# A change to a kernel

A Trainium2 kernel in Tile for eight cores. Each change is traced through the code before it is run; then its result is given, and at the end why.

## The inputs

From the reference program:

~~~python
kernel_name = 'mk_prb_d1_jaxref_r4_2d4126'
~~~

The reference program's inputs, by name, type and shape, before any split over the cores:

~~~text
L0_attn_x: bfloat16 [8, 512, 256]
L0_attn_W_q: bfloat16 [256, 256]
L0_attn_b_q: bfloat16 [256]
L0_attn_W_k: bfloat16 [256, 256]
L0_attn_b_k: bfloat16 [256]
L0_attn_W_v: bfloat16 [256, 256]
L0_attn_b_v: bfloat16 [256]
L0_attn_W_o: bfloat16 [256, 256]
L0_attn_b_o: bfloat16 [256]
L0_attn_rel_k_table: bfloat16 [5, 16]
L0_attn_rel_v_table: bfloat16 [5, 16]
L0_ffn_W_r: bfloat16 [256, 256]
L0_ffn_W_k: bfloat16 [256, 256]
L0_ffn_W_v: bfloat16 [256, 256]
L0_ffn_mu_r: bfloat16 [256]
L0_ffn_mu_k: bfloat16 [256]
~~~

## The kernel

This version passes the check below.

~~~python
import math
import ml_dtypes
import numpy as np
import concourse.replica_groups as rg
from concourse import bass, mybir
from concourse.libnrt import PhysicalAddress
ET = mybir.EngineType
AF = mybir.ActivationFunctionType
ALU = mybir.AluOpType
BF = mybir.dt.bfloat16
F32 = mybir.dt.float32
NCORES = 8
NJ = 4
LIMIT = 41472.0
ORDER = """
warm bn0 ag0 mab sq0 bn1 rc0 ag1 xn0 sq1 tbl bcol rc1 tr0 xn1 eT0 tr1 ebc bn2 K0 eT1 ag2 Q0 bn3 vb K1 eK0 qA0
V0 ag3 eK1 qB0 Q1 rs2 eV0 D1 SC0 SC1 eQ1 E0 misc rvd xn3 D0 xn2 qf0 qA1 E1 tr2 emisc qB1 wtv xb3 R SC2 pdA1
eT2 xb2 SC3 E2 pdA0 Q2 M1 ewv ma0 dgA E3 eQ2 wtr M2 SC4 ewr peA K2 sQ0 E4 qA2 SC5 xb1 eK2 wtk pem E5 M0 V2 qB2
pdB0 SC6 ewk mm0 SC7 xd E6 AV0 AV1 pdB1 sk1 xmr1 E7 md0 SC8 xmr0 dgB E8 M4 SC9 M7 nr0 xmk0 rr00 rr01 E9 nm0
SC10 M5 M6 eV2 AV4 E10 AV5 AV2 xmk1 rr10 M9 rr11 sk0 gR peB SC11 sQ1 th0 ma1 kk10 th1 kk11 mm1 SC12 E11 ek1
gmm kk00 E12 M8 SC13 M3 gr1 ma2 kk01 E13 ma3 gtr SC14 ek0 M12 AV3 E14 md1 SC15 mm3 gr2 kv1 E15 SC16 nr1 M13
eF1 mm2 kv0 E16 nm1 ot0 SC17 eF0 xb0 AV8 E17 AV9 ifV AV10 eO0 M16 AV7 pz0 AV11 pj0 AV6 M17 yo0 md2 SC18 X0 nr2
SC19 nm2 E18 ot1 pz1 ot2 eO1 AV13 AV17 E19 eO2 AV18 pj1 pz2 pj2 yo1 AV14 yo2 AV15 X1 AV12 md30 X2 md31 AV19
nr30 AV16 nm30 nr31 ot30 pz3 nm31 eO30 ot31 pj30 eO31 pj31 yo3 X3
"""
NC_ = 128 + 8 + 2 + 2
def input_shard_spec():
    return {"L0_attn_x": (("core_a", "core_b", "hbm"), None, None)}
def _consts():
    c = np.zeros((128, NC_), np.float32)
    p = np.arange(128)
    c[p, p] = 1.0
    c[p, 128 + p // 16] = 1.0
    c[:, 136] = (p // 16) % 2 == 0
    c[:, 137] = (p // 16) % 2 == 1
    c[0, 138:140] = -1.0
    c[1, 138] = 1.0
    c[2, 139] = 1.0
    return c.astype(ml_dtypes.bfloat16)
def _mask():
    m = (np.arange(128) // 16) % 2 == 0
    return np.repeat(m[:, None], 512, axis=1).astype(ml_dtypes.bfloat16)
def _addr(arm, rank):
    base = arm.logical - arm.logical % NCORES
    return PhysicalAddress.from_phys(rg.logical_to_physical_core_id(base + rank, trn_type="TRN2"))
def kernel(tc, ins, outs):
    nc = tc.nc
    x, out = ins["L0_attn_x"], outs[0]
    W = {k: ins["L0_attn_W_" + k] for k in "qkvo"}
    B = {k: ins["L0_attn_b_" + k] for k in "qkvo"}
    FW = {k: ins["L0_ffn_W_" + k] for k in "rkv"}
    mu = {k: ins["L0_ffn_mu_" + k] for k in "rk"}
    rk, rv = ins["L0_attn_rel_k_table"], ins["L0_attn_rel_v_table"]
    cdram = nc.inline_tensor(_consts(), name="kconsts")
    mdram = nc.inline_tensor(_mask(), name="kmask")
    V, S, G, T = nc.vector, nc.scalar, nc.gpsimd, nc.tensor
    with (
        tc.sbuf_pool(name="sb", bufs=1) as sb,
        tc.psum_pool(name="pss", bufs=2) as pss,
        tc.psum_pool(name="pso", bufs=1) as pso,
        tc.psum_pool(name="psm", bufs=3) as psm,
        tc.manual_schedule(),
    ):
        def tl(shape, name, dt=BF):
            return sb.tile(shape, dt, name=name)
        def pm(shape, name, dt=F32):
            return psm.tile(shape, dt, name=name, tag="m")
        every = [tl([128, NCORES, 256], f"every{j}") for j in range(NJ)]
        Y = [tl([128, 256], f"y{j}") for j in range(NJ)]
        X = tl([128, 4, 256], "X")
        cst = tl([128, NC_], "cst")
        rows = tl([1, 2, 256], "rows")
        bvb, bob, rvb = tl([128, 256], "bvb"), tl([128, 256], "bob"), tl([128, 48], "rvb")
        rkrep = tl([5, 8, 16], "rkrep")
        w = {k: tl([128, 2, 256], "w" + k) for k in "qkvo"}
        fw = {k: tl([128, 2, 256], "fw" + k) for k in "rkv"}
        ident, b8, D = cst[:, 0:128], cst[:, 128:136], cst[0:5, 138:140]
        xv = x[0].rearrange("(j p) c -> p j c", p=128)
        def ld(e, t, src):
            e.dma_start(out=t, in_=src)
        def wsrc(a):
            return a[:, :].rearrange("(a p) d -> p a d", p=128)
        def row(e, i, src):
            ld(e, rows[:, i], src[:].unsqueeze(0))
        ones = tl([128, 512], "ones")
        bq = tl([128, 2, 128], "bq")
        V.memset(bq[:], 0.0)
        maskA = tl([128, 2, 256], "maskA")
        S.preload_act_table_set("sqrt_and_others")
        ld(nc.sync, X[:, 0], xv[:, 0])
        ld(nc.scalar, cst[:], cdram[:, :])
        ld(nc.sync, X[:, 1], xv[:, 1])
        ld(nc.sync, w["k"][:], wsrc(W["k"]))
        ld(nc.sync, w["q"][:], wsrc(W["q"]))
        ld(nc.sync, X[:, 2:4], xv[:, 2:4])
        ld(G, bq[0:1].rearrange("p a b -> p (a b)"), B["q"][:].unsqueeze(0))
        ld(nc.sync, w["v"][:], wsrc(W["v"]))
        ld(nc.sync, maskA[:].rearrange("p a b -> p (a b)"), mdram[:, :])
        ld(nc.sync, bvb[:], B["v"][:].unsqueeze(0).to_broadcast([128, 256]))
        ld(nc.sync, rvb[:], rv[0:3, :].rearrange("r d -> (r d)").unsqueeze(0).to_broadcast([128, 48]))
        ld(nc.sync, rkrep[:], rk[:, :].unsqueeze(1).to_broadcast([5, 8, 16]))
        row(nc.sync, 0, mu["r"])
        row(nc.sync, 1, mu["k"])
        ld(nc.sync, fw["r"][:], wsrc(FW["r"]))
        ld(nc.sync, fw["k"][:], wsrc(FW["k"]))
        ld(nc.sync, bob[:], B["o"][:].unsqueeze(0).to_broadcast([128, 256]))
        ld(nc.sync, fw["v"][:], wsrc(FW["v"]))
        wov = W["o"][:, :].rearrange("(t g r) d -> t r g d", t=2, g=2)
        for t in range(2):
            ld(nc.sync, w["o"][64 * t : 64 * t + 64], wov[t])
        with tc.collective(
            replica_groups=[list(range(NCORES))], shared_outs=[e[:] for e in every], sems=NJ
        ) as cc:
            xnT = tl([128, 2, 514], "xnT")
            KT = tl([128, 2, 514], "KT")
            QAB = tl([128, 2, 2, 512], "QAB")
            VV = tl([128, 4, 2, 16, 17], "VV")
            eps = tl([128, 1], "eps", F32)
            vb = tl([128, 16, 16], "vb")
            nhalf = tl([128, 2], "nhalf", F32)
            okm = tl([128, 2, 128], "okm", mybir.dt.uint16)
            rvd = tl([128, 2, 17], "rvd")
            OT = tl([128, 4, 2, 128], "OT")
            warm = tl([128, 512], "warm")
            V.memset(warm[:], 0.0)
            V.memset(ones[:], 1.0)
            V.memset(eps[:], 1e-5)
            G.memset(nhalf[:], -0.5)
            G.memset(xnT[:, :, 0:2], 0.0)
            G.memset(KT[:, :, 0:2], 0.0)
            G.memset(VV[:, :, 1, :, 16:17], 1.0)
            G.memset(VV[0:1, 0, 0], 0.0)
            G.memset(rvd[:, :, 16:17], 0.0)
            G.memset(okm[:], 1)
            G.memset(OT[:], 0.0)
            def warmup(n):
                ps = pss.tile([128, 2, 512], F32, name="pswarm", tag="s")
                for i in range(n):
                    T.matmul(ps[:, i % 2], lhsT=warm[:, 0:128], rhs=warm[:], start=True, stop=True, skip_group_check=True)
            st = tl([128, 4, 6], "st", F32)
            mv = tl([128, 4, 2], "mv", F32)
            ve = tl([128, 4], "ve", F32)
            rstd = tl([128, 4], "rstd", F32)
            nmr = tl([128, 4], "nmr", F32)
            xn = tl([128, 4, 256], "xn")
            def stats(j):
                V.bn_stats(st[:, j], X[:, j])
                V.bn_aggr(mv[:, j], st[:, j])
            def rs(j0, n):
                s = slice(j0, j0 + n)
                G.tensor_scalar(ve[:, s], mv[:, s, 1], 1e-5, None, ALU.add)
                G.tensor_tensor(rstd[:, s], ve[:, s], nhalf[:, 0:n], ALU.pow)
            def rs_act(j):
                S.activation(ve[:, j : j + 1], mv[:, j, 1:2], AF.Sqrt, bias=eps[:])
            def xnorm(j):
                V.tensor_scalar(xn[:, j], X[:, j], mv[:, j, 0:1], rstd[:, j : j + 1], ALU.subtract, ALU.mult)
            def xnorm_act(j):
                G.tensor_scalar(nmr[:, j : j + 1], mv[:, j, 0:1], rstd[:, j : j + 1], -1.0, ALU.mult, ALU.mult)
                S.activation(xn[:, j], X[:, j], AF.Identity, bias=nmr[:, j : j + 1], scale=rstd[:, j : j + 1])
            psT_ = {}
            def tr(j0, n):
                ps = psT_[j0] = pm([128, 2, n * 128], "psT", BF)
                for j in range(j0, j0 + n):
                    for c in range(2):
                        T.transpose(
                            ps[:, c, 128 * (j - j0) : 128 * (j - j0) + 128], xn[:, j, 128 * c : 128 * c + 128], ident
                        )
            def eT(j0, n):
                V.tensor_copy(xnT[:, :, 2 + 128 * j0 : 2 + 128 * (j0 + n)], psT_[j0][:])
            mAB = tl([128, 2], "mAB", F32)
            def qk_mm(nm, j0, n):
                biased = nm == "q" and j0 == 0
                qk_tile(nm, j0, n)
                ps = ps_[nm, j0]
                for t in range(2):
                    if biased:
                        T.matmul(
                            ps[:, t], lhsT=bq[:, t], rhs=ones[:, 0 : 128 * n], start=(t == 0), stop=False,
                            skip_group_check=True,
                        )
                    for c in range(2):
                        T.matmul(
                            ps[:, t], lhsT=w[nm][:, c, 128 * t : 128 * t + 128],
                            rhs=xnT[:, c, 2 + 128 * j0 : 2 + 128 * (j0 + n)],
                            start=(not biased and c == 0 and t == 0), stop=(c == 1), skip_group_check=True,
                        )
            bcol = tl([128, 2], "bcol", F32)
            def bcol_pe():
                ps = ps_["bcol"] = pm([128, 2], "psbc")
                for t in range(2):
                    T.matmul(
                        ps[:, t : t + 1], lhsT=bq[:, t], rhs=ones[:, 0:1], start=(t == 0), stop=True, skip_group_check=True
                    )
            def e_bcol():
                V.tensor_copy(bcol[:], ps_["bcol"][:])
            Qf = tl([128, 2, 512], "Qf")
            ps_ = {}
            def qk_tile(nm, j0, n):
                if j0 == 0:
                    if "qk0" not in ps_:
                        ps_["qk0"] = pss.tile([128, 2, 512], F32, name="psqk0", tag="s")
                    ps_[nm, j0] = ps_["qk0"][:, "kq".index(nm), 0:256].rearrange("p (a b) -> p a b", a=2)
                else:
                    ps_[nm, j0] = pm([128, 2, 128 * n], "ps" + nm)[:]
            def qk_pe(nm, j0, n):
                qk_mm(nm, j0, n)
            def ev_k(j0, n):
                s = slice(2 + 128 * j0, 2 + 128 * (j0 + n))
                V.tensor_copy(KT[:, :, s], ps_["k", j0])
            def ev_q(j0, n):
                s = slice(128 * j0, 128 * (j0 + n))
                V.tensor_tensor(
                    Qf[:, :, s], ps_["q", j0], bcol[:].unsqueeze(2).to_broadcast([128, 2, 128 * n]), ALU.add
                )
            def q_a(j0, n):
                s = slice(128 * j0, 128 * (j0 + n))
                V.tensor_tensor(QAB[:, 0, :, s], Qf[:, :, s], maskA[:, :, 0 : 128 * n], ALU.mult)
            def q_b(j0, n):
                s = slice(128 * j0, 128 * (j0 + n))
                V.tensor_tensor(QAB[:, 1, :, s], Qf[:, :, s], QAB[:, 0, :, s], ALU.subtract)
            U = [(0, 0, 0), (0, 0, 1)]
            U += [(1, 1, 0), (1, 1, 1), (0, 1, 0), (0, 1, 1)]
            U += [(k, 2, t) for k in (2, 1, 0) for t in range(2)]
            U += [(k, 3, t) for t in range(2) for k in (3, 2, 0, 1)]
            PT = {u: tl([128, 8, 128], f"PT{u[0]}{u[1]}{u[2]}") for u in U}
            pst_ = {}
            def score(u):
                k, j, gp = u
                ps = pss.tile([128, 2, 2, 256], F32, name="pssc", tag="s")
                for t in range(2):
                    for b in range(2):
                        r = 64 * gp + 32 * b
                        T.matmul(
                            ps[:, b, t],
                            lhsT=KT[r : r + 32, t, 2 + 128 * k : 130 + 128 * k],
                            rhs=QAB[r : r + 32, :, t, 128 * j : 128 * j + 128],
                            start=True, stop=True, skip_group_check=True,
                        )
                pst_[u] = ps
            def expu(u):
                k, j, gp = u
                S.activation(
                    PT[u][:].rearrange("p h q -> p (h q)"), pst_[u][:].rearrange("p b t x -> p (b t x)"), AF.Exp, scale=0.25
                )
            def maskp(u):
                k, j, gp = u
                if k == j:
                    G.affine_select(
                        PT[u][:], PT[u][:], [[0, 8], [1, 128]], ALU.is_ge, 0.0, base=-2, channel_multiplier=-1
                    )
                elif k == j - 1:
                    a = PT[u][96:128, :, 0:1]
                    G.affine_select(a, a, [[0, 8], [0, 1]], ALU.is_ge, 0.0, base=30, channel_multiplier=-1)
            po = {}
            def av(u):
                k, j, gp = u
                first = j not in po
                if first:
                    po[j] = pso.tile([128, 272], F32, name="po", tag="o")
                for t in range(2):
                    for b in range(2):
                        for e in range(2):
                            h = 8 * gp + 4 * t + 2 * b + e
                            T.matmul(
                                po[j][:, 17 * h : 17 * h + 17], lhsT=PT[u][:, 4 * b + 2 * t + e],
                                rhs=VV[:, k, 1, h], start=(first and t + b + e == 0), stop=False,
                                skip_group_check=True,
                            )
            def av_md(j, gp=None):
                hs = slice(0, 16) if gp is None else slice(8 * gp, 8 * gp + 8)
                for m in range(2):
                    T.matmul(
                        po[j][:, 17 * hs.start : 17 * hs.stop], lhsT=ident,
                        rhs=md[:, j, m, hs].rearrange("p h d -> p (h d)"),
                        start=False, stop=(m == 1), skip_group_check=True,
                    )
            def hperm(a):
                return a.rearrange("p (t g r) -> p g t r", t=2, g=2)
            def vproj(jp):
                ps = ps_["v", jp] = pm([128, 2, 256], "psv")
                for jj in range(2):
                    j = 2 * jp + jj
                    for c in range(2):
                        T.matmul(
                            ps[:, jj], lhsT=xnT[:, c, 2 + 128 * j : 130 + 128 * j], rhs=hperm(w["v"][:, c]),
                            start=(c == 0), stop=(c == 1),
                        )
            def eV(jp):
                ps = ps_["v", jp]
                V.tensor_tensor(
                    VV[:, 2 * jp : 2 * jp + 2, 1, :, 0:16], ps[:].rearrange("p j (h d) -> p j h d", d=16),
                    vb[:].unsqueeze(1).to_broadcast([128, 2, 16, 16]), ALU.add,
                )
                j0 = 2 * jp
                nc.sync.dma_start(out=VV[1:128, j0 : j0 + 2, 0], in_=VV[0:127, j0 : j0 + 2, 1])
                lo = max(j0, 1)
                nc.sync.dma_start(out=VV[0:1, lo : j0 + 2, 0], in_=VV[127:128, lo - 1 : j0 + 1, 1])
            rd = tl([128, 6], "rd", F32)
            R = tl([128, 2, 8], "R")
            def misc_b():
                ps = ps_["misc"] = pm([128, 8], "psmisc")
                T.matmul(ps[:, 0:2], lhsT=rkrep[:].rearrange("r h d -> r (h d)"), rhs=D, start=True, stop=True)
                for wi in range(2):
                    for c in range(2):
                        T.matmul(
                            ps[:, 2 + 2 * wi + c : 3 + 2 * wi + c], lhsT=rows[:, wi, 128 * c : 128 * c + 128],
                            rhs=ones[0:1, 0:1], start=True, stop=True,
                        )
            def e_misc():
                V.tensor_copy(rd[:], ps_["misc"][:, 0:6])
            def mk_R():
                for m in range(2):
                    V.tensor_scalar(R[:, m], b8, rd[:, m : m + 1], None, ALU.mult)
            pd = tl([128, 2, 2, 512], "pd")
            pe = tl([128, 4, 2, 16], "pe")
            md = tl([128, 4, 2, 16, 17], "md")
            def pdm(hf, m):
                s = slice(256 * hf, 256 * hf + 256)
                V.tensor_tensor(
                    pd[:, m, :, s], Qf[:, :, s], KT[:, :, 1 + m + 256 * hf : 257 + m + 256 * hf], ALU.mult
                )
            def diag_j(ps, s, first=True):
                for t in range(2):
                    o = ps.rearrange("p m (g t r) -> p t m g r", g=2, t=2)[:, t]
                    T.matmul(
                        o, lhsT=Qf[:, t, s], rhs=R[:].rearrange("p m (g r) -> p m g r", g=2), start=(first and t == 0), stop=False,
                        skip_group_check=True,
                    )
                    for m in range(2):
                        T.matmul(o[:, m], lhsT=pd[:, m, t, s], rhs=b8, start=False, stop=True, skip_group_check=True)
            def diag_pe(hf):
                ps = ps_["pst", hf] = pm([128, 2, 2, 16], "pst")
                for jj in range(2):
                    j = 2 * hf + jj
                    diag_j(ps[:, jj], slice(128 * j, 128 * j + 128), jj == 0)
            def pexp(hf):
                S.activation(pe[:, 2 * hf : 2 * hf + 2], ps_["pst", hf][:], AF.Exp, scale=0.25)
            def md_add(j):
                V.tensor_tensor(md[:, j], VV[:, j], rvd[:].unsqueeze(2).to_broadcast([128, 2, 16, 17]), ALU.add)
            def md_mul(j):
                G.tensor_tensor(md[:, j], md[:, j], pe[:, j].unsqueeze(3).to_broadcast([128, 2, 16, 17]), ALU.mult)
            rl = tl([128, 4, 16], "rl", F32)
            On = tl([128, 4, 16, 16], "On")
            def pov(j):
                return po[j][:].rearrange("p (h d) -> p h d", d=17)
            def nrec(j, hs):
                V.reciprocal(rl[:, j, hs], pov(j)[:, hs, 16])
            def nmul(j, hs):
                V.tensor_tensor(
                    On[:, j, hs], pov(j)[:, hs, 0:16],
                    rl[:, j, hs].unsqueeze(2).to_broadcast([128, hs.stop - hs.start, 16]), ALU.mult,
                )
            def ot(j, cs):
                ps = ps_["ot", j, cs[0]] = pm([128, len(cs), 128], "pot", BF)
                for i, c in enumerate(cs):
                    T.transpose(ps[:, i], On[:, j, 8 * c : 8 * c + 8, :].rearrange("p h d -> p (h d)"), ident)
            def eO(j, cs):
                n = len(cs)
                V.copy_predicated(OT[:, j, cs[0] : cs[0] + n], okm[:, 0:n], ps_["ot", j, cs[0]][:])
            py = {}
            xb = tl([128, 4, 256], "xb")
            def xbias(j):
                G.tensor_tensor(xb[:, j], X[:, j], bob[:], ALU.add)
            def proj0(j):
                py[j] = pm([128, 256], "py")
                T.matmul(py[j][:], lhsT=ident, rhs=xb[:, j], start=True, stop=False)
            def proj(j, cs):
                for c in cs:
                    T.matmul(py[j][:], lhsT=OT[:, j, c], rhs=w["o"][:, c], start=False, stop=(c == 1))
            def yout(j):
                V.tensor_tensor(Y[j][:], py[j][:], F[:, j], ALU.add)
            ov = out[:, :, :].rearrange("b (j p) c -> j p b c", p=128)
            def exchange(j):
                for arm in tc.SwitchCoreId(engines=[ET.Pool, ET.SP], n=128):
                    rank = arm.logical % NCORES
                    root = _addr(arm, 0)
                    if rank != 0:
                        mask = rg.get_dma_mask_from_physical(arm.pa.phys, root.phys)
                        cc.remote_dma(
                            every[j][:, rank, :], Y[j][:], remote_sem=cc.sems[j],
                            pid=root.pnc, routing_id=root.rid, dma_engine_mask=mask,
                        )
                    else:
                        if j == 0:
                            cc.wait_entry_barrier(synchronizes=[])
                        n = 0
                        for r in range(1, NCORES):
                            src = _addr(arm, r)
                            n += bin(rg.get_dma_mask_from_physical(src.phys, arm.pa.phys)).count("1")
                        nc.sync.dma_start(out=ov[j][:, 0], in_=Y[j][:])
                        cc.wait_inc(cc.sems[j], n, acquire=[every[j][:]])
                        nc.sync.dma_start(out=ov[j][:, 1:8], in_=every[j][:, 1:8])
            wT = tl([128, 2, 2, 256], "wT")
            xd = tl([128, 2, 512], "xd")
            xm = tl([128, 2, 2, 512], "xm")
            wvT = tl([128, 2, 256], "wvT")
            th = tl([128, 4, 256], "th")
            ka = tl([128, 2, 512], "ka")
            kr = tl([128, 2, 512], "kr")
            F = tl([128, 4, 256], "F")
            def wtr(nm):
                ps = ps_["w", nm] = pm([128, 2, 256], "pswt", BF)
                for a in range(2):
                    for c in range(2):
                        T.transpose(ps[:, c, 128 * a : 128 * a + 128], fw[nm][:, a, 128 * c : 128 * c + 128], ident)
            def e_wv():
                V.tensor_scalar(wvT[:], ps_["w", "v"][:], 0.5, None, ALU.mult)
            def e_w(nm):
                V.tensor_copy(wT[:, "rk".index(nm)], ps_["w", nm][:])
            def xdiff():
                V.tensor_tensor(xd[:], xnT[:, :, 2:514], xnT[:, :, 1:513], ALU.subtract)
            def xmix(nm, c):
                wi = "rk".index(nm)
                V.scalar_tensor_tensor(
                    xm[:, wi, c], xd[:, c], rd[:, 2 + 2 * wi + c : 3 + 2 * wi + c], xnT[:, c, 1:513], ALU.mult, ALU.add
                )
            def ffn_r(jp, jj):
                if jj == 0:
                    ps_["r", jp] = pm([128, 2, 256], "psr")
                s = slice(256 * jp + 128 * jj, 256 * jp + 128 * jj + 128)
                for c in range(2):
                    T.matmul(ps_["r", jp][:, jj], lhsT=xm[:, 0, c, s], rhs=wT[:, 0, c], start=(c == 0), stop=(c == 1))
            def th_(jp):
                S.activation(th[:, 2 * jp : 2 * jp + 2], ps_["r", jp][:], AF.Tanh, scale=0.5)
            def ffn_k(dch, c):
                if c == 0:
                    ps_["kk", dch] = pm([128, 512], "psk")
                T.matmul(
                    ps_["kk", dch][:], lhsT=wT[:, 1, c, 128 * dch : 128 * dch + 128], rhs=xm[:, 1, c],
                    start=(c == 0), stop=(c == 1),
                )
            def e_k(dch):
                ps = ps_["kk", dch][:]
                V.tensor_scalar(kr[:, dch], ps, 0.0, None, ALU.max)
                V.tensor_tensor(ka[:, dch], kr[:, dch], kr[:, dch], ALU.mult)
            def ffn_v(jp):
                ps = ps_["kv", jp] = pm([128, 2, 256], "pskv")
                for jj in range(2):
                    j = 2 * jp + jj
                    for dch in range(2):
                        T.matmul(
                            ps[:, jj], lhsT=ka[:, dch, 128 * j : 128 * j + 128], rhs=wvT[:, dch],
                            start=(dch == 0), stop=(dch == 1),
                        )
            def eF(jp):
                V.scalar_tensor_tensor(
                    F[:, 2 * jp : 2 * jp + 2], th[:, 2 * jp : 2 * jp + 2], 1.0, ps_["kv", jp][:], ALU.add, ALU.mult
                )
            def vbias():
                for t in range(2):
                    G.tensor_tensor(
                        vb[:].rearrange("p (g t r) d -> p g t r d", g=2, t=2)[:, :, t],
                        bvb[:].rearrange("p (t g r d) -> p t g r d", t=2, g=2, d=16)[:, t],
                        rvb[:, 0:16].unsqueeze(1).unsqueeze(1).to_broadcast([128, 2, 4, 16]), ALU.add,
                    )
            def rvdiff():
                G.tensor_tensor(
                    rvd[:, :, 0:16], rvb[:, 16:48].rearrange("p (m d) -> p m d", m=2),
                    rvb[:, 0:16].unsqueeze(1).to_broadcast([128, 2, 16]), ALU.subtract,
                )
            def qf0():
                G.tensor_tensor(Qf[:, :, 0:128], QAB[:, 0, :, 0:128], QAB[:, 1, :, 0:128], ALU.add)
            sqk = tl([128, 2, 2, 512], "sqk")
            R2 = tl([128, 16], "R2")
            red = tl([128, 3], "red")
            m3 = tl([1, 3], "m3", F32)
            bound = tl([1, 1], "bound", F32)
            safe = tl([1, 1], "safe", mybir.dt.int32)
            def sq_k(t):
                G.tensor_tensor(sqk[:, 1, t], KT[:, t, 2:514], KT[:, t, 2:514], ALU.mult)
            def sq_q(t):
                V.tensor_tensor(sqk[:, 0, t], Qf[:, t], Qf[:, t], ALU.mult)
            def g_rel():
                r = R[:].rearrange("p m h -> p (m h)")
                V.tensor_tensor(R2[:], r, r, ALU.mult)
            def g_norms():
                ps = ps_["gn"] = pm([128, 3, 4, 16], "psgn")
                T.matmul(
                    ps[:, 2], lhsT=ones[:, 0:128], rhs=R2[:].unsqueeze(1).to_broadcast([128, 4, 16]),
                    start=True, stop=True, skip_group_check=True,
                )
                for i in range(2):
                    for t in range(2):
                        for j in range(4):
                            T.matmul(
                                ps[:, i, j, 8 * t : 8 * t + 8], lhsT=sqk[:, i, t, 128 * j : 128 * j + 128], rhs=b8,
                                start=False, stop=True, skip_group_check=True,
                            )
            def g_max():
                V.tensor_reduce(red[:], ps_["gn"][:].rearrange("p a j h -> p a (j h)"), mybir.AxisListType.X, ALU.max)
            scr_ = {}
            def g_tr():
                scr_["t"] = pm([128, 512], "psgt")
                ps = ps_["gt"] = scr_["t"][0:1, 0:384].rearrange("p (a k) -> p a k", a=3)
                for i in range(3):
                    T.matmul(
                        ps[:, i], lhsT=red[:, i : i + 1], rhs=ident, start=(i == 0), stop=True, skip_group_check=True
                    )
            def g_flag():
                V.tensor_reduce(m3[:], ps_["gt"], mybir.AxisListType.X, ALU.max)
                V.scalar_tensor_tensor(bound[:], m3[:, 1:2], m3[:, 2:3], m3[:, 0:1], ALU.add, ALU.mult)
                V.tensor_scalar(safe[:], bound[:], LIMIT, None, ALU.is_le)
            def slow_path():
                dsc, Z, ebase = tl([128, 2, 16], "dsc", F32), tl([128, 514], "Z", F32), tl([128, 514], "ebase", F32)
                mx, ls, P = tl([128, 1], "mx", F32), tl([128, 1], "ls", F32), tl([128, 512], "Pslow")
                PTs, dv, o1 = tl([128, 4, 128], "PTs"), tl([128, 2, 16], "dv", F32), tl([128, 16], "o1", F32)
                o2, b8f, qm = tl([128, 16, 16], "o2"), tl([128, 8], "b8f", F32), tl([128, 128], "qm")
                vj, nm = tl([128, 2, 16, 17], "vj"), tl([128, 896], "nmask", F32)
                scr = scr_["t"]
                G.memset(ebase[:], math.e)
                G.memset(nm[:], 0.0)
                G.affine_select(nm[:], nm[:], [[-1, 896]], ALU.is_ge, -1e30, base=382, channel_multiplier=1)
                G.tensor_copy(b8f[:], b8)
                with tc.For_i(0, 4, 1, hint_engines=(), name="slowj") as j:
                    s = bass.ds(j * 128, 128)
                    ps = scr[:, 0:32].rearrange("p (m h) -> p m h", m=2)
                    diag_j(ps, s)
                    V.tensor_copy(dsc[:], ps)
                    V.tensor_copy(vj[:], VV[:, bass.ds(j, 1)].rearrange("p j m h d -> p (j m) h d"))
                    with tc.If(j == 0):
                        V.memset(dsc[0:1, 0], -1e30)
                    V.tensor_tensor(
                        vj[:, :, :, 0:16], vj[:, :, :, 0:16],
                        rvd[:, :, 0:16].unsqueeze(2).to_broadcast([128, 2, 16, 16]), ALU.add,
                    )
                    with tc.For_i(0, 4, 1, hint_engines=(), name="slowh") as r2:
                        for g in range(2):
                            for t in range(2):
                                h0 = 8 * g + 4 * t
                                hd = bass.ds(r2 + h0, 1)
                                V.tensor_scalar(qm[:], Qf[:, t, s], b8f[:, bass.ds(r2 + 4 * g, 1)], None, ALU.mult)
                                T.matmul(scr[:], lhsT=qm[:], rhs=KT[:, t, 2:514], start=True, stop=True)
                                V.scalar_tensor_tensor(
                                    Z[:, 0:512], scr[:], 0.25, nm[:, bass.ds(384 - j * 128, 512)], ALU.mult, ALU.add
                                )
                                V.tensor_scalar(
                                    Z[:, 512:514], dsc[:, :, hd].rearrange("p m h -> p (m h)"), 0.25, None, ALU.mult
                                )
                                V.tensor_reduce(mx[:], Z[:], mybir.AxisListType.X, ALU.max)
                                V.tensor_scalar(Z[:], Z[:], mx[:], None, ALU.subtract)
                                G.tensor_tensor(Z[:], ebase[:], Z[:], ALU.pow)
                                V.tensor_reduce(ls[:], Z[:], mybir.AxisListType.X, ALU.add)
                                V.reciprocal(ls[:], ls[:])
                                V.tensor_scalar(Z[:], Z[:], ls[:], None, ALU.mult)
                                V.tensor_copy(P[:], Z[:, 0:512])
                                for k in range(4):
                                    ks = slice(128 * k, 128 * k + 128)
                                    T.matmul(
                                        scr[:, ks], lhsT=P[:, ks], rhs=ident, start=(k == 0), stop=True,
                                        skip_group_check=True,
                                    )
                                V.tensor_copy(PTs[:].rearrange("p k q -> p (k q)"), scr[:])
                                pa = scr[:, 0:16]
                                for k in range(4):
                                    T.matmul(
                                        pa, lhsT=PTs[:, k],
                                        rhs=VV[:, k, 1, hd, 0:16].rearrange("p h d -> p (h d)"), start=(k == 0), stop=(k == 3),
                                    )
                                V.tensor_copy(dv[:], vj[:, :, hd, 0:16].rearrange("p m h d -> p m (h d)"))
                                V.scalar_tensor_tensor(o1[:], dv[:, 0], Z[:, 512:513], pa, ALU.mult, ALU.add)
                                V.scalar_tensor_tensor(
                                    o2[:, hd].rearrange("p h d -> p (h d)"), dv[:, 1], Z[:, 513:514], o1[:], ALU.mult, ALU.add
                                )
                    for c in range(2):
                        T.matmul(
                            scr[:, 128 * c : 128 * c + 128], lhsT=o2[:, 8 * c : 8 * c + 8].rearrange("p h d -> p (h d)"),
                            rhs=ident, start=(c == 0), stop=True, skip_group_check=True,
                        )
                    V.tensor_copy(OT[:, bass.ds(j, 1)].rearrange("p j c q -> p (j c q)"), scr[:, 0:256])
                G.memset(okm[:], 0)
            def guard():
                r = nc.values_load(
                    safe[:], min_val=0, max_val=1, skip_runtime_bounds_check_because="a comparison writes it: 0 or 1",
                )
                with tc.If(r != 1, preferred_fallthrough_block=True, name="slow"):
                    slow_path()
            def dummy(n):
                ps = pm([128, 512], "psdum")
                for i in range(n):
                    T.matmul(ps[:], lhsT=warm[:, 0:128], rhs=warm[:], start=True, stop=True, skip_group_check=True)
            allh = slice(0, 16)
            hh = (slice(0, 8), slice(8, 16))
            def qmask0(e):
                def f():
                    S.activation(QAB[:, e, :, 0:128], ps_["q", 0], AF.Copy, scale=mAB[:, e : e + 1])
                return f
            ops = {
                "warm": lambda: warmup(7),
                "mab": lambda: V.tensor_copy(mAB[:], cst[:, 136:138]),
                "tbl": lambda: S.preload_act_table_set("exp_and_others"),
                "bcol": bcol_pe, "ebc": e_bcol, "rs2": lambda: rs(2, 2),
                "vb": vbias, "rvd": rvdiff, "misc": misc_b, "emisc": e_misc, "R": mk_R, "qf0": qf0,
                "dgA": lambda: diag_pe(0), "dgB": lambda: diag_pe(1), "peA": lambda: pexp(0), "peB": lambda: pexp(1),
                "pem": lambda: G.memset(pe[0:1, 0, 0], 0.0),
                "wtr": lambda: wtr("r"), "wtk": lambda: wtr("k"), "wtv": lambda: wtr("v"), "ewv": e_wv,
                "ewr": lambda: e_w("r"), "ewk": lambda: e_w("k"), "xd": xdiff,
                "qA0": qmask0(0), "qB0": qmask0(1),
                "qA1": lambda: q_a(1, 1), "qB1": lambda: q_b(1, 1), "qA2": lambda: q_a(2, 2), "qB2": lambda: q_b(2, 2),
            }
            def add(name, fn, *a):
                ops[name] = lambda: fn(*a)
            for j in range(4):
                add(f"bn{j}", V.bn_stats, st[:, j], X[:, j])
                add(f"ag{j}", V.bn_aggr, mv[:, j], st[:, j])
                add(f"xn{j}", xnorm, j)
                add(f"ma{j}", md_add, j)
                add(f"mm{j}", md_mul, j)
                add(f"pz{j}", proj0, j)
                add(f"xb{j}", xbias, j)
                add(f"yo{j}", yout, j)
                add(f"X{j}", exchange, j)
            for j in range(3):
                add(f"md{j}", av_md, j)
                add(f"nr{j}", nrec, j, allh)
                add(f"nm{j}", nmul, j, allh)
                add(f"ot{j}", ot, j, [0, 1])
                add(f"eO{j}", eO, j, [0, 1])
                add(f"pj{j}", proj, j, [0, 1])
            for g in range(2):
                add(f"md3{g}", av_md, 3, g)
                add(f"nr3{g}", nrec, 3, hh[g])
                add(f"nm3{g}", nmul, 3, hh[g])
                add(f"ot3{g}", ot, 3, [g])
                add(f"eO3{g}", eO, 3, [g])
                add(f"pj3{g}", proj, 3, [g])
                add(f"sq{g}", rs_act, g)
                add(f"rc{g}", V.reciprocal, rstd[:, g : g + 1], ve[:, g : g + 1])
                add(f"xmr{g}", xmix, "r", g)
                add(f"xmk{g}", xmix, "k", g)
                add(f"V{2 * g}", vproj, g)
                add(f"eV{2 * g}", eV, g)
                add(f"pdA{g}", pdm, 0, g)
                add(f"pdB{g}", pdm, 1, g)
                for h in range(2):
                    add(f"kk{g}{h}", ffn_k, g, h)
                    add(f"rr{g}{h}", ffn_r, g, h)
                add(f"ek{g}", e_k, g)
                add(f"th{g}", th_, g)
                add(f"kv{g}", ffn_v, g)
                add(f"eF{g}", eF, g)
            for i, (j, n) in enumerate([(0, 1), (1, 1), (2, 2)]):
                add(f"tr{i}", tr, j, n)
                add(f"eT{i}", eT, j, n)
                for c in "kq":
                    add(f"{c.upper()}{i}", qk_pe, c, j, n)
                add(f"eK{i}", ev_k, j, n)
                add(f"eQ{i}", ev_q, j, n)
            for i, u in enumerate(U):
                add(f"SC{i}", score, u)
                add(f"E{i}", expu, u)
                add(f"M{i}", maskp, u)
                add(f"AV{i}", av, u)
            for t in range(2):
                add(f"sk{t}", sq_k, t)
                add(f"sQ{t}", sq_q, t)
            ops.update(gR=g_rel, gmm=g_norms, gr1=g_max, gtr=g_tr, gr2=g_flag, ifV=guard)
            for i in range(10):
                add(f"D{i}", dummy, 1)
            for name in ORDER.split():
                ops[name]()
~~~

## The check

Each version is built for the chip and then run in the instruction-level simulator with its race detector on. The run must end, and the outputs must be finite and agree with the reference within bounds. A version can fail by a data race, a semaphore race, a deadlock, NaN or inf, wrong values, a read of memory that it has not written, or a refusal by the build. The simulator fills memory that was never written with NaN and refuses most reads of bytes that still belong to an earlier tile. Tile gives a tile its slot at its first write; tiles of one tag take their slots in the order in which the code first writes them, while other ready work may be reordered; a deadlock over slots is found when the kernel is built. The race detector takes semaphore waits and drains, with what follows from them, as order. Queue order serves between TensorE's matmuls and transposes, except in the row-tile case below; on another engine it does not order a compute instruction's write after an earlier compute instruction's read, whatever the distance. It also counts as data races, when nothing orders them, two engines on one PSUM bank and 32-partition quadrant, reads included; two matmuls from different row tiles of one tiling mode into one bank and quadrant; and two Pool instructions in which different Q7 cores both read or both write the same 16 partitions, the cores being counted from each operand's start partition. A wait on an engine's compute instruction covers its earlier compute instructions. Most reads of SBUF or PSUM bytes last written under another tensor's name are refused, padding included.

## Change 1, to the kernel above

~~~diff
--- before.py
+++ after.py
@@ -13,15 +13,15 @@
 NJ = 4
 LIMIT = 41472.0
 ORDER = """
-warm bn0 ag0 mab sq0 bn1 rc0 ag1 xn0 sq1 tbl bcol rc1 tr0 xn1 eT0 tr1 ebc bn2 K0 eT1 ag2 Q0 bn3 vb K1 eK0 qA0
-V0 ag3 eK1 qB0 Q1 rs2 eV0 D1 SC0 SC1 eQ1 E0 misc rvd xn3 D0 xn2 qf0 qA1 E1 tr2 emisc qB1 wtv xb3 R SC2 pdA1
-eT2 xb2 SC3 E2 pdA0 Q2 M1 ewv ma0 dgA E3 eQ2 wtr M2 SC4 ewr peA K2 sQ0 E4 qA2 SC5 xb1 eK2 wtk pem E5 M0 V2 qB2
-pdB0 SC6 ewk mm0 SC7 xd E6 AV0 AV1 pdB1 sk1 xmr1 E7 md0 SC8 xmr0 dgB E8 M4 SC9 M7 nr0 xmk0 rr00 rr01 E9 nm0
-SC10 M5 M6 eV2 AV4 E10 AV5 AV2 xmk1 rr10 M9 rr11 sk0 gR peB SC11 sQ1 th0 ma1 kk10 th1 kk11 mm1 SC12 E11 ek1
-gmm kk00 E12 M8 SC13 M3 gr1 ma2 kk01 E13 ma3 gtr SC14 ek0 M12 AV3 E14 md1 SC15 mm3 gr2 kv1 E15 SC16 nr1 M13
-eF1 mm2 kv0 E16 nm1 ot0 SC17 eF0 xb0 AV8 E17 AV9 ifV AV10 eO0 M16 AV7 pz0 AV11 pj0 AV6 M17 yo0 md2 SC18 X0 nr2
-SC19 nm2 E18 ot1 pz1 ot2 eO1 AV13 AV17 E19 eO2 AV18 pj1 pz2 pj2 yo1 AV14 yo2 AV15 X1 AV12 md30 X2 md31 AV19
-nr30 AV16 nm30 nr31 ot30 pz3 nm31 eO30 ot31 pj30 eO31 pj31 yo3 X3
+warm bn0 ag0 mab sq0 bn1 rc0 ag1 xn0 sq1 tbl bcol rc1 tr0 xn1 ebc eT0 tr1 bn3 K0 eT1 bn2 Q0 eK0 vb K1 qA0 V0
+ag3 ag2 eK1 qB0 Q1 rs2 eV0 D1 SC0 SC1 eQ1 E0 misc rvd xn3 D3 emisc qA1 D2 qf0 xn2 D0 E1 qB1 tr2 R xb0 SC2 pdA0
+eT2 xb2 wtv E2 pdA1 SC3 ewv M1 Q2 ma1 E3 K2 ma0 eQ2 M2 SC4 eK2 SC5 E4 wtr M3 qA2 V2 ewr E5 wtk qB2 M4 dgA eV2
+sk0 SC6 peA gR xd SC7 E6 M5 AV4 ewk mm1 AV3 AV2 xmr0 AV5 E7 SC8 xmr1 M6 md1 E8 SC9 xmk0 rr00 M7 rr01 nr1 E9
+xmk1 SC10 rr10 pdB1 sk1 E10 rr11 nm1 kk00 sQ0 kk01 SC11 th0 pdB0 M9 pem M0 ek0 SC12 th1 dgB E11 kk10 mm0 sQ1
+kk11 ma3 AV0 E12 AV1 ek1 SC13 xb1 md0 peB E13 gmm M8 nr0 mm3 ma2 kv1 gr1 nm0 SC14 eF1 M13 gtr M12 E14 ot0 SC15
+gr2 ot1 AV8 E15 mm2 AV10 AV9 kv0 xb3 SC16 eF0 SC17 E16 ifV AV11 eO0 AV7 AV6 eO1 md2 M16 E17 SC18 nr2 pz0 nm2
+pj0 E18 pz1 M17 ot2 yo0 SC19 eO2 X0 pj1 E19 pz2 pj2 yo1 AV13 yo2 AV18 X1 AV14 AV16 X2 AV12 AV15 md30 AV17 nr30
+md31 AV19 nm30 nr31 ot30 pz3 nm31 eO30 ot31 pj30 eO31 pj31 yo3 X3
 """
 NC_ = 128 + 8 + 2 + 2
 def input_shard_spec():
~~~

### Trace

1. The diff has one hunk: it replaces the `ORDER` string. No function body, shape, pool or semaphore changes. Four places follow from it:
   - (a) The early part (`ebc eT0`, `bn3 K0 eT1 bn2`, `D3 emisc qA1 D2`) touches tag "m", `st`, `mv` and `rstd`.
   - (b) The middle moves `wtv`, `wtr`, `V2`, `wtk`, `dgA`, `rr*` and `kk*`, again on tag "m", with scores on tag "s".
   - (c) The accumulators `po`, tag "o", now run j = 1, 0, 2, 3.
   - (d) The tail from `gtr` to `eO1` touches "m" tiles `psgt`, `pot`, `pskv`, plus the `ifV` guard.

2. Capacities. `psm` has `bufs=3`, `pss` has `bufs=2` and `pso` has `bufs=1`. A `pss` tile `[128, 2, 512]` F32 is 4 KiB, two banks, so four banks in all. `pso` takes one bank and `psm` three, which makes eight. The Trainium skill's PSUM page gives 8 banks of 2 KiB per partition, so no fourth "m" bank exists. `tc.manual_schedule()` makes the printed order the order of each engine.

3. Place (a): does any reader run before its writer? `rs2` reads `mv[:, 2:4]`; `ag3 ag2` stand before it, with `bn3` and `bn2` before those. `xn3` and `xn2` follow `rs2`, and `tr2` follows both. `emisc` follows `misc`, and `R` follows `emisc`. `qf0` follows `qA0 qB0`, and `pdA0` follows `qf0`, `eQ1`, `eK0` and `eK1`. The swapped `bn3`/`bn2` write different slices of `st`. Every reader here has its bytes.

4. Place (a), "m" slots. `bcol` and `tr0` are two live tiles; `ebc eT0` free both before `tr1`. `K1` and `V0` are live, then `eK1` frees one before `Q1`. `D1`, `D3`, `D2` and `D0` have no reader, so each ends with its own matmul. `misc` ends at `emisc`. Never more than three are held.

5. Tag "s": `warm`, then `psqk0`, whose last readers are `eK0`, `qA0`, `qB0`. `SC0` takes the warm slot and `SC1` the `psqk0` slot, after `qB0`. From there `SC2` follows `E0`, `SC3` follows `E1`, `SC4` follows `E2`, `SC10` follows `E8`, `SC19` follows `E17`. Each score stands after the exp two places earlier, so this tag advances.

6. Place (b), "m" slots. `wtv`, `Q2`, `K2`: `ewv` stands before `Q2`, and `eQ2`, `eK2` before `wtr`. Then `wtr`, `V2`; `ewr` frees one before `wtk`. `dgA` joins `V2` and `wtk`: three, the limit. `eV2`, `peA` and `ewk` then free them before `rr00`. `rr00/rr01`, `rr10/rr11` and `kk00/kk01` hold three; `th0`, `ek0` and `th1` come before `dgB`. `dgB` and `kk10` make two; `ek1` and `peB` precede `gmm`. All of this closes.

7. Place (c): one "o" slot. Units 2 to 5 are j = 1, and `AV4 AV3 AV2 AV5 md1 nr1 nm1` stand before `AV0`. Then `AV0 AV1 md0 nr0 nm0` stand before `AV8`. Units 6 to 11 and `md2 nr2 nm2` stand before `AV13`. Masks: `M2 M3 M4 M5` precede `AV4`, and `M0 M1` precede `AV0`. `pem` comes before `mm0`, whose `pe[0:1, 0, 0]` it zeroes, and `mm1` reads only `pe[:, 1]`. The j order is free because `first = j not in po` decides `start`. Nothing stops here.

8. Place (d): which "m" tiles are held when `kv0` arrives? The order is `gr1 nm0 SC14 eF1 M13 gtr M12 E14 ot0 SC15 gr2 ot1 AV8 E15 mm2 AV10 AV9 kv0 xb3 SC16 eF0 SC17 E16 ifV AV11 eO0 AV7 AV6 eO1`. Before `gtr`, `psgn` is read by `gr1` and the `pskv` of `kv1` by `eF1`, so all three slots can be free.

9. `gtr` runs `scr_["t"] = pm([128, 512], "psgt")` and writes it: one held. `gr2` reads it, but that is not its last use: `slow_path` has `scr = scr_["t"]` and then writes and reads `scr` in matmuls and copies. So `psgt` is held until the block in `ifV`.

10. `ot0` runs `ps = ps_["ot", j, cs[0]] = pm(...)` for key ("ot", 0, 0): two held. Its only reader is `V.copy_predicated(OT[:, j, ...], ...)` in `eO0`, printed after `ifV`. `ot1` takes key ("ot", 1, 0): three held. Its reader is `eO1`, later still.

11. `kv0` runs `ps = ps_["kv", jp] = pm([128, 2, 256], "pskv")` and its first matmul writes it. That is a fourth tile on a tag of three. Which holder can go before it? `psgt` needs the `ifV` block, which contains TensorE matmuls and so follows `kv0` on TensorE. `ot0` needs `eO0`, which on VectorE follows `eF0` and the block of `ifV`; `eF0` reads what `kv0` would write. `ot1` needs `eO1`, after `eO0`. Each release therefore lies behind `kv0` itself.

12. Could the old order have met the same count? There `kv1` was freed by `eF1` before `kv0`, and only `ot0` stood ahead of the guard: `psgt`, `kv0`, `ot0` make three. The new order adds `ot1` before `kv0`, so the difference is real and the count in step 11 is not a misreading of the tag.

13. Remaining tail, briefly. The okm clearing in `slow_path` still precedes every `eO`. `eF0` needs `th0`, which is earlier. `pz0`, `pz1`, `ot2` lie beyond the stop. No earlier fault was found on the way.

14. Weighing: the reads and writes of places (a) to (c) are ordered with three "m" slots, two "s" slots and one "o" slot. Place (d) is a certain cycle on any schedule that keeps the printed order: `kv0` waits for a slot whose three owners can only be released after `kv0`. The forecast is a deadlock over slots, found when the kernel is built.

Verdict before the run: it deadlocks (chance of passing: 3 in 100).

### Result

The version deadlocked.

~~~text
concourse.bass_interp.DeadlockException: Deadlock detected!
Tile pskv_679 (needed by I-680, InstMatmult from kernel.py::441) is waiting for a slot of tag 'm' of pool 'psm' (bufs=3); all of that tag's slots are held by pot_638, pot_649, psgt_632.
If the tiles on a line above must be live at the same time, raise bufs= for their tag or give some of them another tag.
Core 0, ins I-681, InstMatmult from kernel.py::441 deadlocked waiting for instruction I-680, InstMatmult from kernel.py::441 to start in instruction I-681
Core 0, ins I-682, InstMatmult from kernel.py::441 deadlocked waiting for instruction I-681, InstMatmult from kernel.py::441 to start in instruction I-682
Core 0, ins I-686, InstMatmult from kernel.py::233 deadlocked waiting for instruction I-683, InstMatmult from kernel.py::441 to start in instruction I-686
Core 0, ins I-687, InstMatmult from kernel.py::233 deadlocked waiting for instruction I-686, InstMatmult from kernel.py::233 to start in instruction I-687
Core 0, ins I-688, InstMatmult from kernel.py::233 deadlocked waiting for instruction I-687, InstMatmult from kernel.py::233 to start in instruction I-688
Core 0, ins I-689, InstMatmult from kernel.py::233 deadlocked waiting for instruction I-688, InstMatmult from kernels/tile_own_b
~~~

## Trying a fix

Step 11 found this fault: `pskv_679` is the tile of `kv0`, and the holders `psgt_632`, `pot_638` and `pot_649` are those of `gtr`, `ot0` and `ot1`. The early `ot1` set it off; it has to follow `eF0`, which frees the slot of `kv0`.

~~~diff
--- before.py
+++ after.py
@@ -20,5 +20,5 @@
 xmk1 SC10 rr10 pdB1 sk1 E10 rr11 nm1 kk00 sQ0 kk01 SC11 th0 pdB0 M9 pem M0 ek0 SC12 th1 dgB E11 kk10 mm0 sQ1
 kk11 ma3 AV0 E12 AV1 ek1 SC13 xb1 md0 peB E13 gmm M8 nr0 mm3 ma2 kv1 gr1 nm0 SC14 eF1 M13 gtr M12 E14 ot0 SC15
-gr2 ot1 AV8 E15 mm2 AV10 AV9 kv0 xb3 SC16 eF0 SC17 E16 ifV AV11 eO0 AV7 AV6 eO1 md2 M16 E17 SC18 nr2 pz0 nm2
+gr2 AV8 E15 mm2 AV10 AV9 kv0 xb3 SC16 eF0 SC17 E16 ot1 ifV AV11 eO0 AV7 AV6 eO1 md2 M16 E17 SC18 nr2 pz0 nm2
 pj0 E18 pz1 M17 ot2 yo0 SC19 eO2 X0 pj1 E19 pz2 pj2 yo1 AV13 yo2 AV18 X1 AV14 AV16 X2 AV12 AV15 md30 AV17 nr30
 md31 AV19 nm30 nr31 ot30 pz3 nm31 eO30 ot31 pj30 eO31 pj31 yo3 X3
~~~

`kv0` now takes the third slot beside `psgt` and `ot0`; `eF0` frees it and `ot1` takes it. The guard is entered with three held tiles, but its block allocates none in `psm`. Then `eO0` and `eO1` free two before `pz0`. Later, `pz0`, `pz1`, `ot2` make three, and `yo0` and `eO2` free two before `pz2`. A fault hidden behind the build stop remains possible, yet the masks, scores and accumulators recount cleanly. Chance of passing: 94 in 100.

The patched version passed the check.

The pass confirms that moving `ot1` alone removes the slot cycle, and it shows no second fault; the patched version was not run on a chip. The patch cures the fault and gives up only the early place of `ot1`. "it has to follow `eF0`" is too strong for the printed order: on TensorE `ot1` need only follow `kv0`, and its slot wait then brings it behind `eF0`.

## Why change 1 failed

The rule comes from the code and the message: a tag deadlocks when its slots are all held and every release stands behind the first write of the tile that waits. A tile written before a conditional block and used inside it is held at least until that block ends.

The original order protected these lines by keeping `ot0` after `kv0` and `ot1` after `ifV`, so that `kv0` was the second live tile of its tag and `ot0` the third. The change moved both ahead of `kv0`, which became the fourth.

On a chip. The build stops while the instructions are being ordered, so no program exists and nothing reaches a chip.

The trace in hindsight. The forecast of a deadlock was right. Step 11 decided it, on the lifetimes from steps 9 and 10. Step 12's recount of the original order, "`psgt`, `kv0`, `ot0` make three", also holds, but the step names only `ot1` as added before `kv0` and leaves out that `ot0` moved ahead of it as well.

Step 2 takes the printed order as each engine's order from the name `tc.manual_schedule()` alone. The message's chain, in which I-681 waits for I-680 to start and I-686 for I-683, agrees with that order on TensorE. Step 13 found no earlier fault, and the patched version showed none anywhere.

To carry over. When a hand-written order is permuted, count the live tiles of each tag at every first write, carrying a tile written before a conditional block and used inside it at least to the end of that block. Here `psgt` lives until `ifV`, not until `gr2`.
